# A change to a kernel

A Trainium2 kernel in raw Bass. Each change is traced through the code before it is run; then its result is given, and at the end why.

## The inputs

From the reference program:

~~~python
kernel_name = 'mk_seq_preln_d1_jaxref_r4_61c83c'
_drawn_inputs = setup_inputs
def setup_inputs(seed: int=0):
    np.random.seed(seed)
    _w = jnp.asarray
    def _L0_attn_setup():
        import jax, jax.numpy as jnp
        import numpy as np
        D_MODEL = 256
        N_HEADS = 16
        D_HEAD = D_MODEL // N_HEADS
        B, T = (2, 512)
        EPS = 1e-05
        key = jax.random.key(seed)
        ks = jax.random.split(key, 5)
        s = 1.0 / np.sqrt(D_MODEL)
        return {'x': jax.random.normal(ks[0], (B, T, D_MODEL), dtype=jnp.float32), 'W_q': jax.random.normal(ks[1], (D_MODEL, D_MODEL), dtype=jnp.float32) * s, 'W_k': jax.random.normal(ks[2], (D_MODEL, D_MODEL), dtype=jnp.float32) * s, 'W_v': jax.random.normal(ks[3], (D_MODEL, D_MODEL), dtype=jnp.float32) * s, 'W_o': jax.random.normal(ks[4], (D_MODEL, D_MODEL), dtype=jnp.float32) * s, 'gn_weight': jnp.ones((D_MODEL,), dtype=jnp.float32), 'gn_bias': jnp.zeros((D_MODEL,), dtype=jnp.float32)}
    _L0_attn_in = _L0_attn_setup()
    def _L0_ffn_setup():
        import jax, jax.numpy as jnp
        import numpy as np
        E = 8
        TOPK = 2
        PRIME = 11
        HASH_OFF = 7919
        N_SHARED = 1
        key = jax.random.key(seed)
        ks = jax.random.split(key, 8)
        B, T, C, Hs, Hr = (4, 2048, 256, 512, 256)
        sc = lambda k, shape, fan: jax.random.normal(k, shape, jnp.float32) * fan ** (-0.5)
        return {'x': jax.random.normal(ks[0], (B, T, C), jnp.float32), 't_emb': jax.random.normal(ks[1], (B, C), jnp.float32), 'sw1': sc(ks[2], (C, Hs), C), 'sb1': jnp.zeros((Hs,), jnp.float32), 'sw3': sc(ks[3], (C, Hs), C), 'sb3': jnp.zeros((Hs,), jnp.float32), 'sw2': sc(ks[4], (Hs, C), Hs), 'sb2': jnp.zeros((C,), jnp.float32), 'w1': sc(ks[5], (E, C, Hr), C), 'b1': jnp.zeros((E, Hr), jnp.float32), 'w2': sc(ks[6], (E, Hr, C), Hr), 'b2': jnp.zeros((E, C), jnp.float32)}
    _L0_ffn_in = _L0_ffn_setup()
    _d = {'L0_attn_x': _L0_attn_in['x'], 'L0_attn_W_q': _L0_attn_in['W_q'], 'L0_attn_W_k': _L0_attn_in['W_k'], 'L0_attn_W_v': _L0_attn_in['W_v'], 'L0_attn_W_o': _L0_attn_in['W_o'], 'L0_attn_gn_weight': _L0_attn_in['gn_weight'], 'L0_attn_gn_bias': _L0_attn_in['gn_bias'], 'L0_ffn_t_emb': _L0_ffn_in['t_emb'], 'L0_ffn_sw1': _L0_ffn_in['sw1'], 'L0_ffn_sb1': _L0_ffn_in['sb1'], 'L0_ffn_sw3': _L0_ffn_in['sw3'], 'L0_ffn_sb3': _L0_ffn_in['sb3'], 'L0_ffn_sw2': _L0_ffn_in['sw2'], 'L0_ffn_sb2': _L0_ffn_in['sb2'], 'L0_ffn_w1': _L0_ffn_in['w1'], 'L0_ffn_b1': _L0_ffn_in['b1'], 'L0_ffn_w2': _L0_ffn_in['w2'], 'L0_ffn_b2': _L0_ffn_in['b2']}
    _x0 = _d['L0_attn_x']
    _d['L0_attn_x'] = jax.random.normal(jax.random.fold_in(jax.random.key(seed), 1), (4, 1024, 256), dtype=_x0.dtype)
    del _x0
    return _d
def setup_inputs(seed=0):
    import zlib
    import numpy as np
    out = dict(_drawn_inputs(seed))
    spreads = {'L0_attn_gn_weight': (1.0, 0.2),
     'L0_attn_gn_bias': (0.0, 0.1),
     'L0_ffn_sb1': (0.0, 0.375),
     'L0_ffn_sb3': (0.0, 0.393),
     'L0_ffn_sb2': (0.0, 0.1),
     'L0_ffn_b1': (0.0, 0.503),
     'L0_ffn_b2': (0.0, 0.341)}
    factors = {}
    for name, (base, spread) in spreads.items():
        noise = np.random.default_rng([zlib.crc32(name.encode()), seed]).standard_normal(out[name].shape)
        drawn = base * np.exp(spread * noise) if base else spread * noise
        out[name] = jnp.asarray(drawn.astype(out[name].dtype))
    for name, factor in factors.items():
        out[name] = (out[name] * factor).astype(out[name].dtype)
    return out
~~~

## The kernel

This version passes the check below. Parts that the changes do not touch are left out, as marked.

~~~python
from contextlib import ExitStack
import concourse.bass as bass
from concourse import mybir
F32 = mybir.dt.float32
F32R = mybir.dt.float32r
ALU = mybir.AluOpType
ACT = mybir.ActivationFunctionType
P = 128
NBATCH, T, D = 4, 1024, 256
CB = D // P
NH, DH = 16, 16
EPS = 1e-5
SUPER = 256
NSUP = T // SUPER
PARTS = NBATCH * NSUP
TILES = SUPER // P
CH = 64
# ... lines 18 to 20 left out
PAIRS = 4
NE = 8
HS, HR = 512, 256
MS, MR = HS // P, HR // P
HALF = T // 2
# ... lines 26 to 31 stand in the diff
MASK_W = 3 * P + CH + 4
class SplitWeight:
    def __init__(self, nc, ctx, name, shape, lo_first=False):
        if not lo_first:
            self.hi = ctx.enter_context(nc.sbuf_tensor(name + "_hi", shape, F32R))
        with nc.sbuf_tensor(name + "_raw", shape, F32) as self.raw:
            pass
        self.lo = ctx.enter_context(nc.sbuf_tensor(name + "_lo", shape, F32R))
        if lo_first:
            self.hi = ctx.enter_context(nc.sbuf_tensor(name + "_hi", shape, F32R))
# ... lines 42 to 48 stand in the diff
        def sem(name):
            return ctx.enter_context(nc.semaphore(name))
        banks = [ctx.enter_context(nc.psum_tensor(f"bank{i}", [P, 512], F32)) for i in range(8)]
        p_bank, y_bank = banks[0:4], banks[4]
        a_bank, b_bank, c_bank = banks[5:8]
        last_out_bank = (c_bank, p_bank[2], y_bank, p_bank[3])
        h1_bank, h3_bank = (a_bank, p_bank[0]), (b_bank, p_bank[1])
        t2_bank = (b_bank, a_bank, p_bank[0], p_bank[1])
        e_bank, o_bank = (p_bank[2], p_bank[3], a_bank, b_bank), (y_bank, c_bank)
        def sb(name, shape, dt=F32, stack=ctx):
# ... lines 59 to 65 stand in the diff
        minus_half = sb("minus_half", [P, 4])
        ln_st = sb("ln_st", [P, TILES, 6])
        ln_mv = sb("ln_mv", [P, TILES, 2])
# ... lines 69 to 74 left out
        y_st = sb("y_st", [P, GROUPS, NSUP, 6])
# ... lines 76 to 78 left out
        s1b = sb("s1b", [P, MS])
        s3b = sb("s3b", [P, MS])
        r1b = sb("r1b", [P, NE, MR])
        slot_bias = sb("slot_bias", [P, NE, D])
# ... lines 83 to 89 stand in the diff
            xin = [sb_1(f"xin{i}", [P, TILES, D]) for i in range(NSUP)]
            dec = sb_1("dec", [P, 2, GROUPS, SUPER])
            wqkv_split = SplitWeight(nc, phase1, "wqkv", [P, 3, CB, D])
# ... lines 93 to 99 left out
            vexp = [sb_1(f"vexp{i}", [P, CPS, GROUPS * PAIRS, 32]) for i in range(2)]
            pm = [sb_1(f"pm{p}", [P, CPS * GROUPS, CH]) for p in range(PAIRS)]
            yhi, ylo = [None] * 2, [None] * 2
# ... lines 103 to 109 stand in the diff
            wo_hi = sb_1("wo_hi", [P, CB, D], F32R)
# ... lines 111 to 117 stand in the diff
        sil = [sb(f"sil{i}", [P, HALF]) for i in range(2)]
        gf = [sb(f"gf{i}", [P, HALF]) for i in range(3)]
        ghi0 = sb("ghi0", [P, MS, HALF], F32R)
        glo0 = sb("glo0", [P, MS, HALF], F32R)
        xr = sb("xr", [P, NE, D])
        ghi = [ghi0, sb("ghi1", [P, MS, HALF], F32R)]
        glo = [glo0, sb("glo1", [P, MS, HALF], F32R)]
        ehi = [sb(f"ehi{i}", [P, MR, 2 * P], F32R) for i in range(4)]
        elo = [sb(f"elo{i}", [P, MR, 2 * P], F32R) for i in range(4)]
        def const(name):
            return msk[:, slice(*MASK_COLS[name])]
        def slots_of_y():
            return y_bank[:].rearrange("p (g n s) -> p g s n", g=GROUPS, s=NE)
        def expert_buffer(e):
            return 3 if e == NE - 1 else e % 3
        ident, headmean, causal, parity, fade = (const(n) for n in ("ident", "headmean", "causal", "parity", "fade"))
# ... lines 134 to 140 stand in the diff
        ln_stats, ln_aggr, ln_var, ln_rstd, xn_ready = (sem(n) for n in ("ln_stats", "ln_aggr", "ln_var", "ln_rstd", "xn_ready"))
        t_done, xhi_ready, xlo_ready = sem("t_done"), sem("xhi_ready"), sem("xlo_ready")
        q_done, k_done, v_done, kt_done = (sem(n) for n in ("q_done", "k_done", "v_done", "kt_done"))
        qT_ready, kT_ready, keo_ready, v_copied, kexp_copied = (
            sem(n) for n in ("qT_ready", "kT_ready", "keo_ready", "v_copied", "kexp_copied"))
        sc_done, pm_ready, y_done, yhi_ready, ylo_ready, y_stats = (
            sem(n) for n in ("sc_done", "pm_ready", "y_done", "yhi_ready", "ylo_ready", "y_stats"))
        s_done, s_first, s_ready, s_carried = (sem(n) for n in ("s_done", "s_first", "s_ready", "s_carried"))
        gn_aggr, gn_mean, gn_dev, gn_sq, gn_e, gn_var, gn_ve, gn_rstd, gn_a, gn_ma, gn_ready = (
            sem(n) for n in ("gn_aggr", "gn_mean", "gn_dev", "gn_sq", "gn_e", "gn_var", "gn_ve", "gn_rstd", "gn_a", "gn_ma", "gn_ready"))
        wohi_ready, wolo_ready, bb_ready, ob_done, ob_copied, xres_biased, o_done, x1_ready = (
            sem(n) for n in ("wohi_ready", "wolo_ready", "bb_ready", "ob_done", "ob_copied", "xres_biased", "o_done", "x1_ready"))
        ffn_landed = [sem(f"ffn{i}_landed") for i in range(11)]
# ... lines 154 to 165 stand in the diff
        def ffn_piece(i):
            if i < 2:
                return (sw1_split, sw3_split)[i], slice(0, CB)
            if i == 6:
                return sw2_split, slice(0, MS)
            w, n = (w1_split, i - 2) if i < 6 else (w2_split, i - 7)
            return w, slice(2 * n, 2 * n + 2)
        @block.sync
        def _(sp):
            def load_x(h):
# ... lines 176 to 192 stand in the diff
                    at = slice(first, end)
                    sp.dma_start(out[b].rearrange("p (s d) -> p s d", s=NE)[:, at, :], xr[:, at, :]).then_inc(stored, 16)
            def load_xl(b, half):
                at = slice(4 * half, 4 * half + 4)
                sp.dma_start(xl[:, at, :], x1_dram[b].rearrange("p (s d) -> p s d", s=NE)[:, at, :]).then_inc(xl_landed[half], 16)
            load_x(0)
            sp.dma_start(msk[:], masks).then_inc(msk_landed, 16)
            load_x(1)
            sp.dma_start(dec[:], decay).then_inc(dec_landed, 16)
            load_x(2)
            load_x(3)
# ... lines 204 to 246 stand in the diff
                    load_xl(b + 1, half)
                store(b, (4, 8))
                sp.wait_ge(stored, (b + 1) * 32)
                sp.dma_start(xr[:], x1_dram[b + 1]).then_inc(xr_landed, 16)
            store(last, (4, 7, 8))
            sp.wait_ge(stored, last * 32 + 48)
        @block.tensor
        def _(pe):
            def split_product(o, w, x, first=True, last=True):
                n = len(w)
                for c in range(n):
# ... lines 258 to 263 stand in the diff
                if h:
                    pe.wait_ge(qT_ready, h)
                for c in range(CB):
                    for t in range(TILES):
                        mm = nc.tensor.transpose(b_bank[:, c * SUPER + t * P:c * SUPER + (t + 1) * P],
                                                 xin[h % NSUP][:, t, c * P:(c + 1) * P], ident)
                mm.then_inc(t_done, 1)
            def project_v(h):
# ... lines 272 to 275 left out
                for t in range(TILES):
                    w = [(xhi[:, c, t * P:(t + 1) * P], xlo[:, c, t * P:(t + 1) * P]) for c in range(CB)]
                    mm = split_product(a_bank[:, t * D:(t + 1) * D], w, [(wqkv_split.hi[:, 2, c, :], wqkv_split.lo[:, 2, c, :]) for c in range(CB)])
                mm.then_inc(v_done, 1)
            def project_channels(bank, i, done):
                x = [(xhi[:, c, :], xlo[:, c, :]) for c in range(CB)]
                for g in range(GROUPS):
                    w = [(wqkv_split.hi[:, i, c, g * P:(g + 1) * P], wqkv_split.lo[:, i, c, g * P:(g + 1) * P]) for c in range(CB)]
                    mm = split_product(bank[:, g * SUPER:(g + 1) * SUPER], w, x)
                mm.then_inc(done, 1)
# ... lines 286 to 296 left out
            def k_by_tokens(h):
                pe.wait_ge(kT_ready, h + 1)
                for t in range(TILES):
                    for g in range(GROUPS):
                        o = (t * GROUPS + g) * P
                        mm = nc.tensor.transpose(c_bank[:, o:o + P], kT[:, g, t * P:(t + 1) * P], ident)
                mm.then_inc(kt_done, 1)
            def scores(h):
# ... lines 305 to 315 left out
                for c in range(CPS):
                    for g in range(GROUPS):
                        o = (c * GROUPS + g) * CH
                        for p in range(PAIRS):
                            at = slice(32 * p, 32 * p + 32)
                            mm = nc.tensor.matmul(p_bank[p][:, o:o + CH], keo[at, c, g, :, :],
                                                  qT[h % 2][at, g, c * CH:(c + 1) * CH], start=True, stop=True)
                mm.then_inc(sc_done, 1)
            def state_sums(h):
                pe.wait_ge(kexp_copied, h + 1)
                pe.wait_ge(v_copied, h + 1)
                for c in range(CPS):
                    n = 2 - c % 2
                    for g in range(GROUPS):
                        o = (g * CPS + c) * 32
                        for p in range(PAIRS):
                            r = g * PAIRS + p
                            mm = nc.tensor.matmul(a_bank[32 * p:32 * p + 32, o:o + n * 32].rearrange("p (n e) -> p n e", n=n),
# ... lines 334 to 336 left out
            def from_state(h):
# ... lines 338 to 341 left out
                for c in range(first, CPS):
                    for g in range(GROUPS):
                        o = g * SUPER + c * CH
                        for p in range(PAIRS):
                            at = slice(32 * p, 32 * p + 32)
                            nc.tensor.matmul(y_bank[at, o:o + CH], state[h % 2][at, g, c, :], qT[h % 2][at, g, c * CH:(c + 1) * CH],
                                             start=(c == first and g == 0), stop=False, skip_group_check=True)
            def from_scores(h):
                pe.wait_ge(pm_ready, (h + 1) * PAIRS)
                for c in range(CPS):
                    for g in range(GROUPS):
                        o = g * SUPER + c * CH
                        for p in range(PAIRS):
                            mm = nc.tensor.matmul(y_bank[32 * p:32 * p + 32, o:o + CH], vexp[h % 2][:, c, g * PAIRS + p, :],
# ... lines 356 to 363 left out
            def output_bias(b, bank):
                pe.wait_ge(bb_ready, b + 1)
                for c in range(CB):
                    mm = nc.tensor.matmul(bank[:, 0:D], y_bb[:, c, :], wo_raw[:, c, :], start=(c == 0), stop=(c == CB - 1))
                mm.then_inc(ob_done, 1)
            def output(b, j, bank):
# ... lines 370 to 372 left out
                for i in range(2):
                    w = [(yhi[b % 2][:, c, 2 * j + i, :], ylo[b % 2][:, c, 2 * j + i, :]) for c in range(CB)]
                    mm = split_product(bank[:, i * D:(i + 1) * D], w, [(wo_hi[:, c, :], wo_lo[:, c, :]) for c in range(CB)])
                mm.then_inc(o_done, 1)
            def step(h):
                b, s = h // NSUP, h % NSUP
                if h + 1 < PARTS:
                    project_k(h + 1)
                state_sums(h)
                if b and s == 0:
                    pe.wait_ge(pm_ready, h * PAIRS + 1)
                    head_means(b - 1, p_bank[0])
                if h + 1 < PARTS:
                    project_q(h + 1)
                else:
                    transpose_x2(0, 0)
                    pe.wait_ge(pm_ready, h * PAIRS + 1)
                    output(b - 1, 2, p_bank[2])
                from_state(h)
                if h + 1 == PARTS:
                    transpose_x2(0, 1)
                    pe.wait_ge(pm_ready, h * PAIRS + 2)
                    output(b - 1, 3, p_bank[3])
                    for j in (2, 3):
                        pe.wait_ge(pm_ready, h * PAIRS + (j + 1))
                        transpose_x2(0, j)
                if b and s >= 2 and h + 1 < PARTS:
                    from_scores(h)
                if b and s == 0:
                    head_vars(b - 1, p_bank[0])
                if b and s == 1:
                    pe.wait_ge(pm_ready, h * PAIRS + 2)
                    output_bias(b - 1, p_bank[1])
                if b and s >= 2 and h + 1 < PARTS:
                    for j in range(2 * (s - 2), 2 * (s - 2) + 2):
                        pe.wait_ge(pm_ready, h * PAIRS + (j + 1))
                        output(b - 1, j, p_bank[j])
                if not (b and s >= 2) or h + 1 == PARTS:
                    from_scores(h)
                if h + 1 < PARTS:
                    k_by_tokens(h + 1)
                    project_v(h + 1)
                    if h + 2 < PARTS:
                        transpose_x(h + 2)
                    scores(h + 1)
            def transpose_x2(b, j):
                half, c = j // CB, j % CB
                if j == 0 and not (isinstance(b, int) and b == 0):
                    pe.wait_ge(gelu_ready, b * NE)
                if c == 0:
                    pe.wait_ge(xn2_ready, b * 2 + (half + 1))
                for t in range(4):
                    mm = nc.tensor.transpose(t2_bank[j][:, t * P:(t + 1) * P],
                                             xl[:, 4 * half + t, c * P:(c + 1) * P], ident)
                mm.then_inc(t2_done, 1)
            def shared(b, i):
                half, m = i // MS, i % MS
# ... lines 430 to 434 left out
                for w13, bank, done, read in ((sw1_split, h1_bank, h1_done, sil_ready), (sw3_split, h3_bank, h3_done, gf_ready)):
# ... lines 436 to 438 left out
                    split_product(bank[m % 2][:], w, x).then_inc(done, 1)
            def expert(b, q):
# ... lines 441 to 447 left out
                for m in range(MR):
                    w = [(w1_split.hi[:, e, c, m * P:(m + 1) * P], w1_split.lo[:, e, c, m * P:(m + 1) * P]) for c in range(CB)]
                    mm = split_product(e_bank[q % 4][:, m * 2 * P:(m + 1) * 2 * P], w, x)
                mm.then_inc(e_done, 1)
            def slot(b, s):
                if s in (0, 4):
                    pe.wait_ge(glo_ready, b * 8 + (s + 4))
                if s >= 2:
# ... lines 456 to 462 stand in the diff
                    pe.wait_ge(elo_ready, b * NE + (s + 2))
# ... lines 464 to 471 stand in the diff
                for q in range(3, NE):
                    expert(b, q)
                    slot(b, q - 3)
# ... lines 475 to 505 left out
            pe.wait_ge(x1_ready, last * 4)
# ... lines 507 to 521 left out
        def _(act):
# ... lines 523 to 545 left out
            def high_y(h):
                b, s = h // NSUP, h % NSUP
                act.wait_ge(y_done, h + 1)
# ... lines 549 to 551 left out
                nc.scalar.activation(yhi[b % 2][:, :, :, s * n:(s + 1) * n], slots_of_y(), ACT.Copy).then_inc(yhi_ready, 1)
            def high_wo(b):
# ... lines 554 to 558 left out
                for c in range(CB):
                    hi = nc.scalar.activation(wo_hi[:, c, :], wo_raw[:, c, :], ACT.Copy, scale=y_a[:, c:c + 1])
                hi.then_inc(wohi_ready, 1)
            def copy_bias(b, bank):
                act.wait_ge(ob_done, b + 1)
# ... lines 564 to 570 stand in the diff
                nc.scalar.activation(w.hi[:, at], w.raw[:, at], ACT.Copy).then_inc(ffn_hi, 1)
            def step(h):
                b, s = h // NSUP, h % NSUP
                if b and s == 1:
                    high_wo(b - 1)
                if h + 1 < PARTS:
                    spread_k(h + 1)
                else:
                    for j in range(4):
                        high_x2(0, j)
                if b and s == 1:
                    copy_bias(b - 1, p_bank[1])
                high_y(h)
                if h + 1 < PARTS:
                    copy_k(h + 1)
                if h + 2 < PARTS:
                    high_x(h + 2)
                if h + 1 < PARTS:
                    copy_v(h + 1)
                if h in HIGH_STEPS:
                    high_ffn(HIGH_STEPS.index(h))
            def high_x2(b, j):
                half, c = j // CB, j % CB
# ... lines 594 to 604 left out
            def high_gate(b, i):
                act.wait_ge(gf_ready, b * 8 + (i + 1))
                nc.scalar.activation(ghi[i // MS][:, i % MS, :], gf[i % 3][:], ACT.Copy).then_inc(ghi_ready, 1)
# ... lines 608 to 626 left out
            for i in (1, 0, 2):
                act.dma_start(wqkv_split.raw[:, i], wattn[:, i]).then_inc(w_landed[i], 16)
            for i in (1, 0, 2):
                act.wait_ge(w_landed[i], 16)
                nc.scalar.activation(wqkv_split.hi[:, i], wqkv_split.raw[:, i], ACT.Copy).then_inc(whi_ready, 1)
# ... lines 632 to 640 left out
            for h in range(PARTS):
                step(h)
# ... lines 643 to 646 left out
            high_wo(last)
            silu(0, 2)
            silu(0, 3)
            copy_bias(last, p_bank[3])
            high_gate(0, 2)
# ... lines 652 to 658 stand in the diff
                    silu(b + 1, i)
                    if i:
                        high_gate(b + 1, i - 1)
            experts(last, False)
        @block.vector
        def _(dve):
# ... lines 665 to 667 left out
            def ln_sums(h):
                x = xin[h % NSUP]
                dve.wait_ge(x_landed[h % NSUP], (h // NSUP + 1) * 16)
# ... lines 671 to 678 left out
                nc.vector.tensor_scalar(ln_ve[:], ln_mv[:, :, 1], EPS, None, ALU.add).then_inc(ln_var, 1)
# ... lines 680 to 689 left out
            def decay_k(h):
                dve.wait_ge(k_done, h + 1)
                nc.vector.tensor_tensor(kT[:], c_bank[:].rearrange("p (g t) -> p g t", g=GROUPS), dec[:, 1],
                                        ALU.mult).then_inc(kT_ready, 1)
            def decay_q(h):
                dve.wait_ge(q_done, h + 1)
                nc.vector.tensor_tensor(qT[h % 2][:], b_bank[:].rearrange("p (g t) -> p g t", g=GROUPS), dec[:, 0],
                                        ALU.mult).then_inc(qT_ready, 1)
            def mask_scores(h, pairs):
                dve.wait_ge(sc_done, h + 1)
                for p in pairs:
                    nc.vector.tensor_tensor(pm[p][:], p_bank[p][:].rearrange("p (a i) -> p a i", i=CH),
                                            causal.unsqueeze(1).broadcast_to([P, CPS * GROUPS, CH]), ALU.mult).then_inc(pm_ready, 1)
            def add_state(h):
                b, s = h // NSUP, h % NSUP
                now = state[h % 2]
                dve.wait_ge(s_done, h + 1)
# ... lines 707 to 709 left out
                else:
                    dve.wait_ge(s_carried, b * (NSUP - 1) + s)
                    nc.vector.tensor_tensor(now[:, :, 1:3, :], sums[:, :, 0:2, :],
                                            now[:, :, 0, :].unsqueeze(2).broadcast_to([P, GROUPS, 2, 32]), ALU.add).then_inc(s_first, 1)
                dve.wait_ge(s_first, h + 1)
                nc.vector.tensor_tensor(now[:, :, 3:5, :], sums[:, :, 2:4, :],
                                        now[:, :, 2, :].unsqueeze(2).broadcast_to([P, GROUPS, 2, 32]), ALU.add).then_inc(s_ready, 1)
            def carry_state(h):
                if h % NSUP == NSUP - 1:
# ... lines 719 to 721 left out
                for g in range(GROUPS):
                    ts = nc.vector.tensor_scalar(then[:, g, 0, :], now[:, g, CPS, :], fade[:, g:g + 1], None, ALU.mult)
                ts.then_inc(s_carried, 1)
            def low_y(h):
# ... lines 726 to 736 stand in the diff
            def gn_channels(b):
                passed(y_stats, (b + 1) * NSUP)
                for g in range(GROUPS):
                    ag = nc.vector.bn_aggr(y_mv[:, g, :], y_st[:, g, :, :].rearrange("p s k -> p (s k)"))
                ag.then_inc(gn_aggr, 1)
            def gn_spread(b, bank):
# ... lines 743 to 746 left out
                nc.vector.tensor_tensor(y_dd[:], y_d[:], y_d[:], ALU.mult).then_inc(gn_sq, 1)
                dve.wait_ge(gn_sq, b + 1)
                nc.vector.tensor_tensor(y_e[:], y_dd[:], y_mv[:, :, 1], ALU.add).then_inc(gn_e, 1)
            def gn_eps(b, bank):
                dve.wait_ge(gn_var, b + 1)
                nc.vector.tensor_scalar(y_ve[:], bank[:, 8:8 + GROUPS], EPS, None, ALU.add).then_inc(gn_ve, 1)
            def gn_affine(b):
                dve.wait_ge(gn_rstd, b + 1)
                nc.vector.tensor_tensor(y_a[:], y_r[:], gn_w[:], ALU.mult).then_inc(gn_a, 1)
                dve.wait_ge(gn_a, b + 1)
                nc.vector.tensor_tensor(y_ma[:], y_mh[:], y_a[:], ALU.mult).then_inc(gn_ma, 1)
                dve.wait_ge(gn_ma, b + 1)
                nc.vector.tensor_tensor(y_b[:], gn_b[:], y_ma[:], ALU.subtract).then_inc(gn_ready, 1)
            def low_wo(b):
# ... lines 761 to 763 left out
                for c in range(CB):
                    lo = nc.vector.scalar_tensor_tensor(wo_lo[:, c, :], wo_raw[:, c, :], y_a[:, c:c + 1], wo_hi[:, c, :].bitcast(F32),
                                                        ALU.mult, ALU.subtract)
                lo.then_inc(wolo_ready, 1)
            def residual(b, j, bank):
                dve.wait_ge(xres_biased, b * 4 + (j + 1))
                dve.wait_ge(o_done, b * 4 + (j + 1))
                part = xres[:, 2 * j:2 * j + 2, :].rearrange("p s d -> p (s d)")
                nc.vector.tensor_tensor(part, bank[:], part, ALU.add).then_inc(x1_ready, 1)
            def step(h):
                b, s = h // NSUP, h % NSUP
                if h + 1 < PARTS:
                    mask_scores(h, range(PAIRS))
                    add_state(h)
                    if b and s == 0:
                        gn_spread(b - 1, p_bank[0])
                    decay_k(h + 1)
                    decay_q(h + 1)
                    carry_state(h)
                else:
                    mask_scores(h, (2,))
                    add_state(h)
                    mask_scores(h, (3, 0, 1))
                    low_x2(0, 0)
                    low_x2(0, 1)
                    low_x2(0, 2)
                    low_x2(0, 3)
                if b and s == 1:
                    low_wo(b - 1)
                if h + 3 < PARTS:
                    ln_sums(h + 3)
                elif h + 3 == PARTS:
                    ln2_sums(0, 0)
                elif h + 2 == PARTS:
# ... lines 798 to 816 stand in the diff
                    gn_affine(b - 1)
            def ln2_sums(b, half):
                dve.wait_ge(xl_landed[half], (b + 1) * 16)
                for t in range(4):
                    bs = nc.vector.bn_stats(ln2_st[:, t, :], xl[:, 4 * half + t, :])
                bs.then_inc(ln2_stats, 1)
                passed(ln2_stats, b * 2 + (half + 1))
# ... lines 824 to 826 left out
                dve.wait_ge(ln2_aggr, b * 2 + (half + 1))
                nc.vector.tensor_scalar(ln2_ve[:], ln2_mv[:, :, 1], EPS, None, ALU.add).then_inc(ln2_var, 1)
            def ln2_apply(b, half):
                dve.wait_ge(ln2_rstd, b * 2 + (half + 1))
                for t in range(4):
                    ts = nc.vector.tensor_scalar(xl[:, 4 * half + t, :], xl[:, 4 * half + t, :], ln2_mv[:, t, 0:1], ln2_r[:, t:t + 1],
                                                 ALU.subtract, ALU.mult)
                ts.then_inc(xn2_ready, 1)
            def low_x2(b, j):
                half, c = j // CB, j % CB
                dve.wait_ge(x2hi_ready, b * 4 + (j + 1))
                at = slice(half * HALF, (half + 1) * HALF)
# ... lines 839 to 843 left out
            def gate(b, i):
# ... lines 845 to 849 left out
                nc.vector.scalar_tensor_tensor(gf[i % 3][:], h3_bank[i % 2][:], s3b[:, m:m + 1], sil[i % 2][:],
                                               ALU.add, ALU.mult).then_inc(gf_ready, 1)
            def low_gate(b, i):
                half, m = i // MS, i % MS
                dve.wait_ge(ghi_ready, b * 8 + (i + 1))
                nc.vector.tensor_tensor(glo[half][:, m, :], gf[i % 3][:], ghi[half][:, m, :].bitcast(F32),
# ... lines 856 to 858 left out
                dve.wait_ge(ehi_ready, b * NE + (q + 1))
                nc.vector.tensor_tensor(elo[k][:], hf[q % 2][:], ehi[k][:].bitcast(F32), ALU.subtract).then_inc(elo_ready, 1)
            def add_slot(b, s):
# ... lines 862 to 868 stand in the diff
                low_gate(b, 2 * MS - 1)
                for q in range(2, NE):
                    if more and q in (2, 4):
                        ln2_sums(b + 1, q // 2 - 1)
                    low_expert(b, q)
                    if more and q in (2, 4):
                        ln2_apply(b + 1, q // 2 - 1)
# ... lines 876 to 885 left out
            def low_w(i):
                lo, raw, hi = (w[:, (1, 0, 2)[i]] for w in (wqkv_split.lo, wqkv_split.raw, wqkv_split.hi))
                dve.wait_ge(whi_ready, i + 1)
                nc.vector.tensor_tensor(lo, raw, hi.bitcast(F32), ALU.subtract).then_inc(wlo_ready, 1)
# ... lines 890 to 929 left out
        def _(pool):
# ... lines 931 to 939 left out
            def spread_bias(b):
                pool.wait_ge(gn_ready, b + 1)
                if b:
# ... lines 943 to 951 stand in the diff
                w, at = ffn_piece(i)
                passed(ffn_hi, i + 1)
                nc.gpsimd.tensor_tensor(w.lo[:, at], w.raw[:, at], w.hi[:, at].bitcast(F32), ALU.subtract).then_inc(ffn_lo, 1)
            def step(h):
                b, s = h // NSUP, h % NSUP
                if b and s == 0:
                    gn_power(b - 1)
                if b and s == 1:
                    spread_bias(b - 1)
                if h + 3 < PARTS:
                    ln_power(h + 3)
                if h + 3 >= PARTS and h + 1 < PARTS:
                    ln2_power(0, h + 3 - PARTS)
                if b and s == 0:
                    pool.wait_ge(gn_ready, b)
                elif h + 3 < PARTS:
# ... lines 968 to 977 stand in the diff
                    low_ffn(LOW_STEPS.index(h))
            def ln2_power(b, half):
                pool.wait_ge(ln2_var, b * 2 + (half + 1))
                nc.gpsimd.tensor_tensor(ln2_r[:], ln2_ve[:], minus_half[:], ALU.pow).then_inc(ln2_rstd, 1)
            def experts(b, more):
                pool.wait_ge(xr_landed, (b + 1) * 16)
                nc.gpsimd.tensor_tensor(xr[:], xr[:], slot_bias[:], ALU.add).then_inc(biased, 1)
# ... lines 985 to 1003 stand in the diff
            for h in range(3):
                ln_power(h)
            for h in range(PARTS):
                step(h)
# ... lines 1008 to 1014 stand in the diff
def constants():
    import numpy as np
# ... lines 1017 to 1027 left out
    masks[:, slice(*MASK_COLS["causal"])] = np.tile(time[None, :] >= time[:, None], (2, 1))
# ... lines 1029 to 1069 left out
~~~

## The check

Each version is built for the chip and then run in the instruction-level simulator with its race detector on. The run must end, and the outputs must be finite and agree with the reference within bounds. A version can fail by a data race, a semaphore race, a deadlock, NaN or inf, wrong values, a read of memory that it has not written, or a refusal by the build. The simulator fills memory that was never written with NaN and refuses most reads of bytes that still belong to an earlier tile.

## Change 1, to the kernel above

~~~diff
--- before.py
+++ after.py
@@ -26,6 +26,7 @@
 WARM_UP = (5, 2)
 ORDER = [NE - 1] + list(range(NE - 1))
 HIGH_STEPS = (0, 1, 2, 3, 4, 6, 7, 8, 10, 11, 12)
+LOAD_STEPS = (0, 1, 2, 3, 4, 5, 6, 7, 9)
 LOW_STEPS = (2, 3, 4, 6, 7, 8, 10, 11, 12, 14, 15)
 MASK_COLS = dict(ident=(0, P), blockmask=(P, 2 * P), headmean=(2 * P, 3 * P), causal=(3 * P, 3 * P + CH),
                   parity=(3 * P + CH, 3 * P + CH + 2), fade=(3 * P + CH + 2, 3 * P + CH + 4))
@@ -42,7 +43,16 @@
     def flat(self, part, first=0, end=None):
         a = part[:, first:end]
         return a.rearrange("p a b -> p (a b)") if len(a.shape) == 3 else a.rearrange("p a b c -> p (a b c)")
+class JoinedWeight:
+    def __init__(self, nc, ctx, name, shape):
+        p, n, *rest = shape
+        with ExitStack() as at:
+            at.enter_context(nc.sbuf_tensor(name + "_before", shape, F32))
+            self.raw = at.enter_context(nc.sbuf_tensor(name + "_raw", shape, F32))
+        self.both = ctx.enter_context(nc.sbuf_tensor(name + "_both", [p, 2 * n, *rest], F32R))
+        self.hi, self.lo = self.both[:, 0:n], self.both[:, n:2 * n]
 def moe_retention(nc, xa, xs, wattn, gnw, gnb, sw1, sw3, sw2, w1, w2, sb1, sb3, b1, sb2, b2, decay, masks, out):
+    bias_dram = nc.dram_tensor("bias_scratch", [NE, D], F32).ap()
     x1_dram = nc.dram_tensor("x1_scratch", [NBATCH, P, NE * D], F32).ap()
     last = NBATCH - 1
     with ExitStack() as ctx:
@@ -59,7 +69,7 @@
             return stack.enter_context(nc.sbuf_tensor(name, shape, dt))
         sw1_split = SplitWeight(nc, ctx, "sw1", [P, CB, HS])
         sw3_split = SplitWeight(nc, ctx, "sw3", [P, CB, HS])
-        sw2_split = SplitWeight(nc, ctx, "sw2", [P, MS, D], lo_first=True)
+        sw2_split = JoinedWeight(nc, ctx, "sw2", [P, MS, D])
         msk = sb("msk", [P, MASK_W])
         gn_w = sb("gn_w", [P, GROUPS])
         gn_b = sb("gn_b", [P, GROUPS])
@@ -83,7 +93,7 @@
         xres = sb("xres", [P, NE, D])
         hf = [xres[:, MR * i:MR * (i + 1), :] for i in range(2)]
         w1_split = SplitWeight(nc, ctx, "w1", [P, NE, CB, HR], lo_first=True)
-        w2_split = SplitWeight(nc, ctx, "w2", [P, NE, MR, D], lo_first=True)
+        w2_split = JoinedWeight(nc, ctx, "w2", [P, NE, MR, D])
         with ExitStack() as phase1:
             def sb_1(name, shape, dt=F32):
                 return sb(name, shape, dt, phase1)
@@ -103,7 +113,7 @@
             for i in range(2):
                 yhi[i] = sb_1(f"yhi{i}", [P, GROUPS, NE, P], F32R)
                 if i:
-                    with nc.sbuf_tensor("slot_scratch", [P, 2, D], F32) as slot_scratch:
+                    with nc.sbuf_tensor("slot_scratch", [P, 3, D], F32) as slot_scratch:
                         pass
                 ylo[i] = sb_1(f"ylo{i}", [P, GROUPS, NE, P], F32R)
             wo_raw = sb_1("wo_raw", [P, CB, D])
@@ -111,7 +121,7 @@
             wo_lo = sb_1("wo_lo", [P, CB, D], F32R)
             y_bb = sb_1("y_bb", [P, GROUPS, P])
             o_bias = sb_1("o_bias", [P, D])
-            sbias, bias7 = slot_scratch[:, 0, :], slot_scratch[:, 1, :]
+            bias_in = slot_scratch[0:NE]
         xl = sb("xl", [P, NE, D])
         x2hi = sb("x2hi", [P, CB, T + P], F32R)
         x2lo = sb("x2lo", [P, CB, T + P], F32R)
@@ -134,7 +144,8 @@
         x_landed = [sem(f"x_landed{i}") for i in range(NSUP)]
         w_landed = [sem(f"w{n}_landed") for n in "qkvo"]
         dec_landed, msk_landed, gn_landed = sem("dec_landed"), sem("msk_landed"), sem("gn_landed")
-        xres_landed, x1_stored = sem("xres_landed"), sem("x1_stored")
+        xres_landed = [sem(f"xres{j}_landed") for j in range(4)]
+        x1_stored = [sem(f"x1{j}_stored") for j in range(4)]
         whi_ready, wlo_ready, v_cleared, kexp_cleared, half_set = (
             sem(n) for n in ("whi_ready", "wlo_ready", "v_cleared", "kexp_cleared", "half_set"))
         dve_passed, pool_passed = sem("dve_passed"), sem("pool_passed")
@@ -154,12 +165,13 @@
         ffn_scaled, ffn_hi, ffn_lo = sem("ffn_scaled"), sem("ffn_hi"), sem("ffn_lo")
         c2_landed, bias_landed, xr_landed, stored = (sem(n) for n in ("c2_landed", "bias_landed", "xr_landed", "stored"))
         xl_landed = [sem(f"xl{i}_landed") for i in range(2)]
-        bias_ready, bias_part = sem("bias_ready"), sem("bias_part")
+        bias_part, bias_stored, slots_landed = sem("bias_part"), sem("bias_stored"), sem("slots_landed")
         ln2_stats, ln2_aggr, ln2_var, ln2_rstd, xn2_ready = (
             sem(n) for n in ("ln2_stats", "ln2_aggr", "ln2_var", "ln2_rstd", "xn2_ready"))
         t2_done, x2hi_ready, x2lo_ready = sem("t2_done"), sem("x2hi_ready"), sem("x2lo_ready")
         h1_done, h3_done, sil_ready, gf_ready, ghi_ready, glo_ready = (
             sem(n) for n in ("h1_done", "h3_done", "sil_ready", "gf_ready", "ghi_ready", "glo_ready"))
+        o_half = sem("o_half")
         e_done, gelu_ready, ehi_ready, elo_ready, slot_done, biased, o_ready = (
             sem(n) for n in ("e_done", "gelu_ready", "ehi_ready", "elo_ready", "slot_done", "biased", "o_ready"))
         block = ctx.enter_context(nc.Block())
@@ -176,17 +188,24 @@
                 if h >= NSUP:
                     sp.wait_ge(t_done, h - NSUP + 1)
                 sp.dma_start(xin[h % NSUP][:], xa[h]).then_inc(x_landed[h % NSUP], 16)
-            def load_ffn(i):
+            def load_ffn(i, half):
                 w, at = ffn_piece(i)
+                n = (at.stop - at.start) // 2
+                at = slice(at.start + n * half, at.start + n * (half + 1))
                 src = (sw1, sw3, w1, w1, w1, w1, sw2, w2, w2, w2, w2)[i]
                 sp.dma_start(w.raw[:, at], src[:, at]).then_inc(ffn_landed[i], 16)
-            def store_x1(b):
-                sp.wait_ge(x1_ready, (b + 1) * 4)
-                sp.dma_start(x1_dram[b], xres[:]).then_inc(x1_stored, 16)
-            def next_xres(b):
+            def slots_of(x, j):
+                return x.rearrange("p (s d) -> p s d", s=NE)[:, 2 * j:2 * j + 2, :]
+            def store_x1(b, j):
+                sp.wait_ge(x1_ready, b * 4 + (j + 1))
+                sp.dma_start(slots_of(x1_dram[b], j), xres[:, 2 * j:2 * j + 2, :]).then_inc(x1_stored[j], 16)
+            def next_xres(b, j):
                 if b:
-                    sp.wait_ge(x1_stored, b * 16)
-                sp.dma_start(xres[:], xs[b]).then_inc(xres_landed, 16)
+                    sp.wait_ge(x1_stored[j], b * 16)
+                sp.dma_start(xres[:, 2 * j:2 * j + 2, :], slots_of(xs[b], j)).then_inc(xres_landed[j], 16)
+            def load_slot_bias(j):
+                at = slice(2 * j, 2 * j + 2)
+                sp.dma_start(slot_bias[:, at, :], bias_dram[at].partition_broadcast(P)).then_inc(slots_landed, 16)
             def store(b, ends):
                 for first, end in zip((0,) + ends, ends):
                     sp.wait_ge(o_ready, b * NE + end)
@@ -204,43 +223,67 @@
             sp.dma_start(gn_w[:], gnw).then_inc(gn_landed, 16)
             sp.dma_start(gn_b[:], gnb).then_inc(gn_landed, 16)
             load_x(4)
-            load_ffn(0)
+            load_ffn(0, 0)
+            load_ffn(0, 1)
             load_x(5)
-            load_ffn(1)
-            sp.dma_start(slot_bias[:], b2.partition_broadcast(P)).then_inc(bias_landed, 16)
-            sp.dma_start(sbias, sb2.partition_broadcast(P)).then_inc(bias_landed, 16)
-            load_x(6)
+            load_ffn(1, 0)
+            load_ffn(1, 1)
+            sp.dma_start(bias_in[:, 0, :], b2).then_inc(bias_landed, 16)
+            sp.dma_start(bias_in[1:NE, 1, :], b2[0:NE - 1]).then_inc(bias_landed, 16)
+            sp.dma_start(bias_in[0:1, 1, :], b2[NE - 1:NE]).then_inc(bias_landed, 16)
+            sp.dma_start(bias_in[:, 2, :], sb2.partition_broadcast(NE)).then_inc(bias_landed, 16)
             sp.dma_start(wo_raw[:], wattn[:, 3]).then_inc(w_landed[3], 16)
             for dst, src in ((s1b, sb1), (s3b, sb3), (r1b, b1)):
                 sp.dma_start(dst[:], src).then_inc(c2_landed, 16)
-            load_x(7)
-            load_ffn(2)
-            load_x(8)
-            load_ffn(3)
-            load_x(9)
-            load_ffn(4)
-            next_xres(0)
-            for h in range(10, 14):
-                load_x(h)
-                load_ffn(h - 5)
-            store_x1(0)
-            next_xres(1)
-            load_x(14)
-            load_ffn(9)
-            load_x(15)
-            load_ffn(10)
-            sp.wait_ge(t_done, PARTS - 2)
-            load_xl(0, 0)
-            store_x1(1)
-            next_xres(2)
-            sp.wait_ge(t_done, PARTS)
-            load_xl(0, 1)
-            store_x1(2)
-            next_xres(last)
-            sp.wait_ge(y_done, PARTS)
+            def step(h):
+                b, s = h // NSUP, h % NSUP
+                sp.wait_ge(sc_done, h + 1)
+                if b and s == 3:
+                    store_x1(b - 1, 0)
+                if b >= 2 and s == 0:
+                    store_x1(b - 2, 2)
+                if h in LOAD_STEPS:
+                    load_ffn(2 + LOAD_STEPS.index(h), 0)
+                sp.wait_ge(s_done, h + 1)
+                if b and s == 3:
+                    store_x1(b - 1, 1)
+                if b >= 2 and s == 0:
+                    store_x1(b - 2, 3)
+                if h in LOAD_STEPS:
+                    load_ffn(2 + LOAD_STEPS.index(h), 1)
+                sp.wait_ge(y_done, h + 1)
+                if b == 0:
+                    next_xres(0, s)
+                if b >= 2 and s < 2:
+                    next_xres(b - 1, 2 * s)
+                    next_xres(b - 1, 2 * s + 1)
+                if h == 3:
+                    sp.wait_ge(bias_part, 4)
+                    sp.dma_start(bias_dram, bias_in[:, 0, :]).then_inc(bias_stored, 16)
+                if h == 10:
+                    sp.wait_ge(bias_stored, 16)
+                if h in (10, 14):
+                    load_slot_bias((h - 10) // 2)
+                    load_slot_bias((h - 10) // 2 + 1)
+                if h + 3 <= PARTS:
+                    sp.wait_ge(t_done, h + 3)
+                if h + 6 < PARTS:
+                    load_x(h + 6)
+                if h == 11:
+                    load_xl(0, 0)
+                if h == 13:
+                    load_xl(0, 1)
+            for h in range(PARTS):
+                step(h)
             sp.dma_start(xr[:], x1_dram[0]).then_inc(xr_landed, 16)
-            store_x1(last)
-            sp.wait_ge(x1_stored, NBATCH * 16)
+            for j in (2, 3):
+                store_x1(last - 1, j)
+            for j in range(4):
+                next_xres(last, j)
+            for j in range(4):
+                store_x1(last, j)
+            for j in range(4):
+                sp.wait_ge(x1_stored[j], NBATCH * 16)
             with sp.Fori(0, last) as b:
                 sp.wait_ge(t2_done, (b + 1) * 4)
                 for half in range(2):
@@ -258,6 +301,13 @@
                     for j, (l, r) in enumerate(((0, 0), (1, 0), (0, 1))):
                         mm = nc.tensor.matmul(o, w[c][l], x[c][r], start=first and c == 0 and j == 0,
                                               stop=last and c == n - 1 and j == 2)
+                return mm
+            def wide_product(o, x, w):
+                n = len(w)
+                for c in range(n):
+                    hi, lo = x[c]
+                    nc.tensor.matmul(o.rearrange("p (k d) -> p k d", k=2), hi, w[c], start=c == 0, stop=c == n - 1, skip_group_check=True)
+                    mm = nc.tensor.matmul(o[:, 0:D], lo, w[c][:, 0, :], start=False, stop=c == n - 1, skip_group_check=True)
                 return mm
             def transpose_x(h):
                 pe.wait_ge(xn_ready, h + 1)
@@ -456,7 +506,7 @@
                     pe.wait_ge(o_ready, b * NE + (s - 1))
                 half, at = s // 4, slice(s % 4 * P, (s % 4 + 1) * P)
                 g = [(ghi[half][:, m, at], glo[half][:, m, at]) for m in range(MS)]
-                w = [(sw2_split.hi[:, m, :], sw2_split.lo[:, m, :]) for m in range(MS)]
+                w = [sw2_split.both[:, m::MS, :] for m in range(MS)]
                 if s == 0:
                     pe.wait_ge(elo_ready, b * NE + 2)
                 elif s < NE - 1:
@@ -464,8 +514,8 @@
                 for e, part in (((s - 1) % NE, 1), (s, 0)):
                     k = expert_buffer(e)
                     g += [(ehi[k][:, m, part * P:(part + 1) * P], elo[k][:, m, part * P:(part + 1) * P]) for m in range(MR)]
-                    w += [(w2_split.hi[:, e, m, :], w2_split.lo[:, e, m, :]) for m in range(MR)]
-                split_product(o_bank[s % 2][:, 0:D], g, w).then_inc(slot_done, 1)
+                    w += [w2_split.both[:, e::NE, m, :] for m in range(MR)]
+                wide_product(o_bank[s % 2][:], g, w).then_inc(slot_done, 1)
             def experts(b, more):
                 for q in range(3):
                     expert(b, q)
@@ -564,7 +614,7 @@
                 nc.scalar.activation(o_bias[:], bank[:, 0:D], ACT.Copy).then_inc(ob_copied, 1)
             def high_ffn(i):
                 w, at = ffn_piece(i)
-                act.wait_ge(ffn_landed[i], 16)
+                act.wait_ge(ffn_landed[i], 32)
                 if i >= 6:
                     nc.scalar.activation(w.raw[:, at], w.raw[:, at], ACT.Copy, scale=0.5 if i == 6 else 0.25).then_inc(ffn_scaled, 1)
                     act.wait_ge(ffn_scaled, i - 5)
@@ -652,7 +702,8 @@
             for i in range(4, 8):
                 silu(0, i)
                 high_gate(0, i - 1)
-            act.wait_ge(x1_stored, NBATCH * 16)
+            for j in range(4):
+                act.wait_ge(x1_stored[j], NBATCH * 16)
             with act.Fori(0, last) as b:
                 experts(b, True)
                 for i in range(2 * MS):
@@ -726,11 +777,12 @@
                 b, s = h // NSUP, h % NSUP
                 at = slice(s * (SUPER // NE), (s + 1) * (SUPER // NE))
                 if h == NSUP:
-                    dve.wait_ge(bias_ready, 1)
+                    dve.wait_ge(bias_stored, 16)
                 dve.wait_ge(yhi_ready, h + 1)
                 nc.vector.tensor_tensor(ylo[b % 2][:, :, :, at], slots_of_y(), yhi[b % 2][:, :, :, at].bitcast(F32),
                                         ALU.subtract).then_inc(ylo_ready, 1)
             def y_sums(h):
+                dve.wait_ge(y_done, h + 1)
                 for g in range(GROUPS):
                     st = nc.vector.bn_stats(y_st[:, g, h % NSUP, :], y_bank[:, g * SUPER:(g + 1) * SUPER])
                 st.then_inc(y_stats, 1)
@@ -798,19 +850,24 @@
                     ln2_sums(0, 1)
                 if b and s == 0:
                     gn_eps(b - 1, p_bank[0])
+                if h + 1 == PARTS:
+                    y_sums(h)
+                    gn_channels(b)
+                    for j in (2, 3):
+                        residual(b - 1, j, p_bank[j])
+                    low_y(h)
+                    return
+                low_y(h)
+                y_sums(h)
                 if h + 3 < PARTS:
                     ln_apply(h + 3)
-                elif h + 3 == PARTS:
-                    ln2_apply(0, 0)
+                else:
+                    ln2_apply(0, h + 3 - PARTS)
                 if b and s >= 2:
                     for j in range(2 * (s - 2), 2 * (s - 2) + 2):
                         residual(b - 1, j, p_bank[j])
-                low_y(h)
-                y_sums(h)
                 if h + 2 < PARTS:
                     low_x(h + 2)
-                elif h + 2 == PARTS:
-                    ln2_apply(0, 1)
                 if s == NSUP - 1:
                     gn_channels(b)
                 if b and s == 0:
@@ -862,7 +919,9 @@
                 if s == 0:
                     dve.wait_ge(biased, b + 1)
                 dve.wait_ge(slot_done, b * NE + (s + 1))
-                nc.vector.tensor_tensor(xr[:, s, :], o_bank[s % 2][:, 0:D], xr[:, s, :], ALU.add).then_inc(o_ready, 1)
+                nc.vector.tensor_tensor(xr[:, s, :], o_bank[s % 2][:, 0:D], xr[:, s, :], ALU.add).then_inc(o_half, 1)
+                dve.wait_ge(o_half, b * NE + (s + 1))
+                nc.vector.tensor_tensor(xr[:, s, :], o_bank[s % 2][:, D:2 * D], xr[:, s, :], ALU.add).then_inc(o_ready, 1)
             def experts(b, more):
                 low_expert(b, 0)
                 low_expert(b, 1)
@@ -943,9 +1002,9 @@
                     pool.wait_ge(ob_done, b)
                 nc.gpsimd.tensor_copy(y_bb[:], y_b[:].unsqueeze(2).broadcast_to([P, GROUPS, P])).then_inc(bb_ready, 1)
             def bias_xres(b):
-                pool.wait_ge(xres_landed, (b + 1) * 16)
                 pool.wait_ge(ob_copied, b + 1)
                 for j in range(4):
+                    pool.wait_ge(xres_landed[j], (b + 1) * 16)
                     part = xres[:, 2 * j:2 * j + 2, :]
                     nc.gpsimd.tensor_tensor(part, part, o_bias[:].unsqueeze(1).broadcast_to([P, 2, D]), ALU.add).then_inc(xres_biased, 1)
             def low_ffn(i):
@@ -968,10 +1027,8 @@
                     pool.wait_ge(xn_ready, h + 4)
                 elif h + 1 < PARTS:
                     pool.wait_ge(xn2_ready, h + 4 - PARTS)
-                if h == 0:
-                    slot_bias_sums()
                 if h == 1:
-                    slot_bias_means()
+                    slot_biases()
                 if b and s == 1:
                     bias_xres(b - 1)
                 if h in LOW_STEPS:
@@ -985,19 +1042,16 @@
                 if more:
                     ln2_power(b + 1, 0)
                     ln2_power(b + 1, 1)
-            def slot_bias_sums():
-                pool.wait_ge(bias_landed, 32)
-                nc.gpsimd.tensor_scalar(sbias, sbias, 0.5, None, ALU.mult)
-                nc.gpsimd.tensor_copy(bias7, slot_bias[:, NE - 1, :]).then_inc(bias_part, 1)
-                for i, s in enumerate(reversed(range(NE))):
-                    pool.wait_ge(bias_part, i + 1)
-                    before = slot_bias[:, s - 1, :] if s else bias7
-                    nc.gpsimd.tensor_tensor(slot_bias[:, s, :], slot_bias[:, s, :], before, ALU.add).then_inc(bias_part, 1)
-            def slot_bias_means():
-                pool.wait_ge(bias_part, NE + 1)
-                nc.gpsimd.tensor_scalar(slot_bias[:], slot_bias[:], 0.25, None, ALU.mult).then_inc(bias_part, 1)
-                pool.wait_ge(bias_part, NE + 2)
-                nc.gpsimd.tensor_tensor(slot_bias[:], slot_bias[:], sbias.unsqueeze(1).broadcast_to([P, NE, D]), ALU.add).then_inc(bias_ready, 1)
+            def slot_biases():
+                pool.wait_ge(bias_landed, 64)
+                at = bias_in[:, 0, :]
+                nc.gpsimd.tensor_tensor(at, at, bias_in[:, 1, :], ALU.add).then_inc(bias_part, 1)
+                pool.wait_ge(bias_part, 1)
+                nc.gpsimd.tensor_scalar(at, at, 0.5, None, ALU.mult).then_inc(bias_part, 1)
+                pool.wait_ge(bias_part, 2)
+                nc.gpsimd.tensor_tensor(at, at, bias_in[:, 2, :], ALU.add).then_inc(bias_part, 1)
+                pool.wait_ge(bias_part, 3)
+                nc.gpsimd.tensor_scalar(at, at, 0.5, None, ALU.mult).then_inc(bias_part, 1)
             nc.gpsimd.memset(minus_half[:], -0.5).then_inc(half_set, 1)
             pool.wait_ge(half_set, 1)
             nc.gpsimd.memset(kexp[:], 0.0).then_inc(kexp_cleared, 1)
@@ -1008,7 +1062,7 @@
             gn_power(last)
             spread_bias(last)
             bias_xres(last)
-            pool.wait_ge(bias_ready, 1)
+            pool.wait_ge(slots_landed, 64)
             with pool.Fori(0, last) as b:
                 experts(b, True)
             experts(last, False)
~~~

### Trace

1. Hunks in order.
 - `LOAD_STEPS` added. `JoinedWeight` holds hi and lo in one `both` tensor, with `raw` over its second half; sw2 and w2 use it. `bias_dram` added.
 - `slot_scratch` grows to [P,3,D] and `bias_in` is its first 8 partitions.
 - Per-quarter semaphores for xres and x1; `bias_stored`, `slots_landed`, `o_half` added; `bias_ready` removed.
 - The SP queue becomes a `step(h)` loop.
 - PE gains `wide_product` over a whole bank, and `add_slot` adds two halves.
 - ACT waits `ffn_landed` 32.
 - DVE runs `low_y`/`y_sums` before `ln_apply`/`residual`, with a special last step.
 - Pool computes slot biases on 8 partitions.

2. `JoinedWeight` placement. `_before` takes n rows at the base and `_raw` the next n; both are released, and `both` with 2n rows starts at that base. So `raw` lies exactly on `lo = both[:, n:2n]`, the aliasing that `SplitWeight(lo_first=True)` also gives. `high_ffn` writes hi from raw, and Pool then writes `w.lo = w.raw - w.hi` element on element after `passed(ffn_hi, i + 1)`. Total size is unchanged. `JoinedWeight` has no `flat`; no printed line calls `flat` on sw2 or w2, and left-out lines cannot be judged.

3. `wide_product`. For sw2, `both[:, m::4, :]` picks rows m and m+4, hi and lo, as [P,2,256]. For w2, `both[:, e::8, m, :]` picks e and e+8. The output is 512 fp32, one bank, within the limit.
 At c=0, `start` clears the bank and writes all 512 columns. The second matmul adds lo·w_hi into columns 0:256. Result: hi·w_hi + lo·w_hi in the left half and hi·w_lo on the right, the same three terms. Operands are (o, stationary g, moving w), matching the call.

4. `add_slot`. The first add increments `o_half`; the second waits `b*NE+(s+1)` and increments `o_ready`. PE reuses the bank at s>=2 after `o_ready` `b*NE+(s-1)`, which covers slot s-2's second add. Store also waits `o_ready`. For the next batch, DVE queues its gates behind the adds, and `glo_ready` gates slot 0. Both halves are read before reuse.

5. Slot biases. Four DMAs raise `bias_landed` to 64 and Pool waits for all of it. Row 1 holds b2[s-1], with partition 0 from b2[7]. ((b2+prev)/2+sb2)/2 equals the old 0.25 and 0.5 weights. Each Pool step waits on the previous `bias_part`.
 SP at h=3 waits 4, stores, then `bias_stored`. DVE's first write to `ylo[1]`, over the scratch (3 KiB inside 8 KiB), waits `bias_stored` at h=4. SP waits 16 at h=10 before the broadcasts: j=0,1 there and j=2,3 at h=14. Pool waits `slots_landed` 64. The DRAM write and read are ordered.

6. SP loop, x loads. `load_x(4)` and `load_x(5)` are issued in the prologue, and step h loads h+6 after `t_done >= h+3`, the same condition as inside `load_x`. x6 is issued in step 0, which needs y_done 1 and t_done 3, both from PE step 0; DVE wants it in step 3. x15 goes out in step 9 for DVE step 12. No cycle.

7. FFN loads. Pieces 2..10 go at h=0..7 and 9; ACT reads them at h=2,3,4,6,7,8,10,11,12. Every load precedes its use by at least two steps. Each piece has two halves of 16, and the wait is 32, so no partial count can satisfy it.

8. xres and x1. Batch 0 quarters 0 and 1 are stored at h=7 (residuals in DVE step 6), quarters 2 and 3 at h=8 (DVE step 7). `next_xres(1, ...)` at h=8,9 waits each `x1_stored[j]` 16. Pool step 9 waits `xres_landed[j]` 32 after `spread_bias(1)`, so PE's y_done 10, which SP step 9 needs, is not held behind it. Batch 2 quarters 0 and 1 go at h=15, quarters 2 and 3 after the loop, then the last batch follows. ACT waits each at 64. Counts close.

9. Could `load_xl(0, 0)` at h=11 read unstored DRAM or overwrite live x? All four `x1_stored[j] >= 16` waits passed by step 9. xl overlays xin0..3; half 0 needs x12 and x13 transposed, and step 11 waits t_done 14. Half 1 at h=13 waits 16. xr now loads after y_done 16 without the former x1_ready wait of 12. PE issues `output(2, 2..3)` before `from_scores(15)`, and matmuls complete in order, so y_done 16 covers those reads too.

10. DVE reorder. `ln_apply(h+3)` now follows `low_y(h)`, hence y_done h+1. PE step h transposes only h+2, so y_done does not need it. Pool's `xn_ready` wait h+4 comes after `ln_power(h+3)` and `spread_bias`. At s>=2 PE runs `from_scores` before the outputs, so residual after low_y cannot lock. `ln2_apply(0, h+3-16)` gives halves 0 and 1 at h=13 and 14.

11. Last step: `y_sums(15)` now precedes `low_y`, waiting only y_done 16. ACT's `high_y(15)` reads y_bank after the same count. Formerly `yhi_ready` kept DVE behind ACT. Are the two reads ordered? No printed line orders them; lines 549-551 of `high_y` are left out. The Trainium skill's PSUM page says two engines reading one bank and quadrant at once can collide, reads included. No bytes are written, so an access-conflict detector that needs a write stays silent; whether this check flags reads against reads is not shown. y_bank's later overwriting by the last output needs the low part made by `low_y`, now the later DVE reader, though that output's wait lines are left out.

12. Remaining: `gn_channels(3)` still follows y_sums; residuals (2, 2..3) read p_bank[2] and p_bank[3], and PE's later use waits `x1_ready` 12. No value changes.

13. Weighing: counts, aliases and arithmetic close. The riskiest new access is the unordered pair of y_bank reads in step 15. For values, `dve.wait_ge(y_done, h + 1)` closes it, since both only read finished data; a bank conflict remains possible. The forecast is a pass, with a conflict report as the main alternative.

Verdict before the run: it passes the check (chance of passing: 70 in 100).

### Result

The version failed with a data race.

~~~text
PsumBankConflict: PSUM bank conflict (core 0): Activation READ(bank4) and the earlier DVE READ(bank4) both use PSUM bank 4, partitions 0-31, and nothing orders them: the earlier instruction is DVE instruction #410 and engine Activation is only synchronized with DVE instructions through #402.
Prior Instruction I-5625 : DVE BNStats out=[dt.float32@y_st_set+42:[[48, 128], [1, 6]]] in=[dt.float32@bank4_set+256:[[512, 128], [1, 256]]]  update:S[y_stats]++1
Current Instruction I-4657 : ACT Activation wait:S[o_done]>=8 out=[dt.float32r@yhi1_set+96:[[2048, 128], [128, 16], [1, 32]]] in=[dt.float32@bank4_set:[[512, 128], [256, 2], [1, 8], [8, 32]], 0, 1, 0] func=ActivationFunctionType.Copy  update:S[yhi_ready]++1
~~~

## Trying a fix

Step 11 found it: the message's DVE `BNStats` is `y_sums(15)`, its group 1 at bank4+256; the Activation writing yhi1+96 is `high_y(15)`. Both follow `y_done` 16 only. `y_sums` must wait for `yhi_ready`, which lets it stay ahead of `low_y`.

~~~diff
--- before.py
+++ after.py
@@ -783,5 +783,5 @@
                                         ALU.subtract).then_inc(ylo_ready, 1)
             def y_sums(h):
-                dve.wait_ge(y_done, h + 1)
+                dve.wait_ge(yhi_ready, h + 1)
                 for g in range(GROUPS):
                     st = nc.vector.bn_stats(y_st[:, g, h % NSUP, :], y_bank[:, g * SUPER:(g + 1) * SUPER])
~~~

`yhi_ready` h+1 comes with the completion of `high_y(h)`, itself behind `y_done` h+1, so the bank reads become ordered. In step 15 DVE has already passed `low_x2(0, 3)`, so ACT has only `high_y` ahead of it and needs nothing later from DVE; no cycle appears. Earlier steps already make this wait in `low_y`. The remaining risk is a second fault in the reworked loads or the expert phase that the early stop hid. Chance of passing: 82 in 100.

The patched version passed the check.

The run confirms that the wait cures the reported fault and shows no second one; the patched version was not run on a chip. In the last step it gives up the overlap of ACT's read with `y_sums(15)` and with the DVE work queued between that and `low_y(15)`. The argument that no cycle appears rests in part on lines 549-551 of `high_y`, which are left out; the run ended, which bears it out. "Both follow `y_done` 16 only" is too narrow: the message shows ACT also waiting `o_done`. "`y_sums` must wait for `yhi_ready`" is too strong if it means a wait of its own: `low_y(h)` placed before `y_sums(h)` would bring the same wait by queue order.

## Why change 1 failed

The Trainium skill's PSUM page decides the case: two engines on one bank and quadrant must be ordered, reads included. It measured ScalarE-read against VectorE-read raising `PSUM_COLLISION`, mostly with wrong data, so on a chip the results would be at risk whenever the two reads overlap (not run).

Before the change, `low_y(h)` stood first, and its `dve.wait_ge(yhi_ready, h + 1)` held the in-order DVE queue behind ACT's read.

The trace in hindsight. Step 11 found the pair and then let it go: "No bytes are written, so an access-conflict detector that needs a write stays silent". It leaned on a detector that judges bytes, though it left open whether this check flags reads against reads. It had just cited the PSUM page, which counts such reads as a collision.

Step 13 kept a conflict report as the main alternative, yet let the `y_done` wait close the risk "for values". The page reports that colliding readers mostly get wrong data, so finished contents do not make the reads safe.

Step 10 checked the new order only where `low_y` still comes first, which is where `yhi_ready` still orders the engines.

To carry over. When a PSUM reader on one engine is moved ahead of the wait that kept it behind another engine's reader of the same bank, look for another ordering between the two; two unordered reads of one bank × quadrant by different engines count as a conflict even though no byte changes.
